# A change to a kernel

A Trainium2 kernel in Tile. Each change is traced through the code before it is run; then its result is given, and at the end why.

## The kernel

This version passes the check below. Parts that the changes do not touch are left out, as marked.

~~~python
from contextlib import ExitStack
import concourse.bass as bass
import concourse.tile as tile
from concourse import mybir
from concourse._compat import with_exitstack
from concourse.masks import make_identity
F32 = mybir.dt.float32
BF16 = mybir.dt.bfloat16
I32 = mybir.dt.int32
U16 = mybir.dt.uint16
AF = mybir.ActivationFunctionType
ALU = mybir.AluOpType
PSUM = bass.MemoryType.PSUM
DRAM = bass.MemoryType.DRAM
P = 128
EPS = 1e-5
GRP = 52
SUB = 4
RUNS = 4
RED = 8
# ... lines 21 to 39 left out
):
    nc = tc.nc
    N, D = x.shape
    H = w1aT.shape[1]
    E = src.shape[0]
    NT = E // P
# ... lines 46 to 48 left out
    RUN = NS // RUNS
    NPAD = NS - NT
    W = D + 2
    const = ctx.enter_context(tc.tile_pool(name="const", bufs=1))
    dram = ctx.enter_context(tc.tile_pool(name="dram", bufs=1, space=DRAM))
# ... lines 54 to 56 left out
    ep = by_edge.enter_context(tc.tile_pool(name="edge", bufs=1))
# ... lines 58 to 63 left out
    iota_i = const.tile([P, P], I32, name="iota_i")
    nc.gpsimd.iota(iota_i, pattern=[[1, P]], base=0, channel_multiplier=0)
    iota = const.tile([P, P], F32, name="iota")
    nc.vector.tensor_copy(iota, iota_i)
    diff_i = const.tile([P, P], I32, name="diff_i")
    nc.gpsimd.iota(diff_i, pattern=[[1, P]], base=0, channel_multiplier=-1)
    before = const.tile([P, P], F32, name="before")
    nc.vector.tensor_scalar(before, diff_i, 0.0, None, op0=ALU.is_gt)
    ones = const.tile([P, P], F32, name="ones")
# ... lines 73 to 94 left out
        nc.scalar.dma_start(t, bass.AP(tensor=ap.tensor, offset=ap.offset, ap=[[0, P], [1, ap.shape[0]]]))
# ... lines 96 to 102 left out
    ahead = 2
# ... lines 104 to 121 left out
    hi = ep.tile([P, NT], BF16, name="hi")
# ... lines 123 to 134 left out
        nc.vector.scalar_tensor_tensor(idx, a, float(NS), b, op0=ALU.mult, op1=ALU.add)
    with tc.tile_pool(name="sort", bufs=1) as sp, tc.tile_pool(name="sort_ps", bufs=1, space=PSUM) as spp:
# ... lines 137 to 143 left out
        cnt = sp.tile([P, NB], F32, name="cnt")
# ... lines 145 to 149 left out
        ps = spp.tile([P, 2, NB], F32, name="cnt_ps")
# ... lines 151 to 158 left out
        tiles = sp.tile([P, NB], F32, name="tiles")
# ... lines 160 to 168 left out
        part_f = sp.tile([P, 1], F32, name="part_f")
        nc.vector.tensor_copy(part_f, part_i)
        nc.vector.tensor_scalar(lastidx, last, part_f, None, op0=ALU.add)
        pads = sp.tile([P, NB], F32, name="pads")
        nc.vector.scalar_tensor_tensor(pads, tiles, float(P), total, op0=ALU.mult, op1=ALU.subtract)
# ... lines 174 to 201 left out
    with (
        tc.tile_pool(name="slot", bufs=2) as slp,
        tc.tile_pool(name="slot1", bufs=1) as slp1,
        tc.tile_pool(name="orow", bufs=2) as op,
        tc.tile_pool(name="ew", bufs=3) as ew,
        tc.tile_pool(name="eps", bufs=2, space=PSUM) as eps_p,
# ... lines 208 to 210 left out
        state = {"i": 0}
# ... lines 212 to 215 left out
            slot = slp1.tile([P, n], F32, name="slot", padded_shape=[P, CH * GRP])
# ... lines 217 to 243 left out
            orow = op.tile([P, GRP, W], F32, name="orow")
# ... lines 245 to 292 left out
    with (
        tc.tile_pool(name="rd", bufs=3) as rp,
        tc.tile_pool(name="rd_ps", bufs=6, space=PSUM) as rpp,
    ):
        was = None
        for t0 in range(0, RUN, RED):
            rt = rp.tile([P, RUNS, RED, W], F32, name="rt")
            nc.sync.dma_start(rt, rows_v[:, :, t0 : t0 + RED, :])
            oh = rp.tile([P, RUNS, RED, P], F32, name="oh")
# ... lines 302 to 324 left out
    with (
        tc.tile_pool(name="node1", bufs=1) as n1,
        tc.tile_pool(name="nw", bufs=3) as nw,
        tc.tile_pool(name="nw_ps", bufs=2, space=PSUM) as nps,
    ):
        for b in range(NB):
            nc.gpsimd.indirect_dma_start(
                out=agg[:, b, :],
                out_offset=None,
# ... lines 334 to 377 left out
            st = nw.tile([P, SUB, 6], F32, name="st")
# ... lines 379 to 382 left out
        nc.scalar.activation(rstd, mv[:, :, 1], AF.Sqrt, bias=eps)
        nc.vector.reciprocal(rstd, rstd)
        for b in range(NB):
            nc.vector.tensor_scalar(
                y[:, b, :], y[:, b, :], mv[:, b, 0:1], rstd[:, b : b + 1], op0=ALU.subtract, op1=ALU.mult
            )
        nc.sync.dma_start(out[: NF * P].rearrange("(b p) f -> p b f", p=P), y[:, :NF, :])
        nc.sync.dma_start(out[NF * P :], y[:REM, NF, :])
# ... lines 391 to 408 stand in the diff
EARLY = 14
# ... lines 410 to 417 stand in the diff
@with_exitstack
def fast_path(
    ctx: ExitStack,
    tc: tile.TileContext,
# ... lines 422 to 440 left out
):
    nc = tc.nc
    D, N = xT.shape
    H = w1aT.shape[1]
    NT = srcT.shape[1]
    E = NT * P
    NB = N // P + 1
    NGR = NT // NG
    REM = N - (NB - 1) * P
    NE = len(EPOCHS)
    W = H + 2
# ... lines 452 to 458 stand in the diff
    class Epoch:
        pass
    class Step:
# ... lines 462 to 472 stand in the diff
    def low_of(b, n, first=0):
        _, mean, dev = edges_of(b, n, first)
        return max(0, int(mean - dev)) // P
# ... lines 476 to 482 stand in the diff
        return max(0, int(mean - dev)) * QUAD // P
    def own_of(b, nodes, k, lo, hi_):
        g = order[k]
        return max(
            0, min((g + hi_ / BLK) * N / NGR, b * P + nodes) - max((g + lo / BLK) * N / NGR, b * P)
        )
    epochs, at_blk = [], 0
    for e, n in enumerate(EPOCHS):
        ep_ = Epoch()
        ep_.first, ep_.end = at_blk, at_blk + n
        at_blk += n
        blks = range(ep_.first, ep_.end)
# ... lines 495 to 501 stand in the diff
        ep_.low = by_bin(low_of(0, n, ep_.first), low_of(NB - 1, n, ep_.first))
        ep_.steps, lo = [], by_bin(0, 0)
        for t in FULL if e == 0 else ():
            at = next(k for k in range(n) if low_of(0, k) >= t)
            hi_ = by_bin(t, low_of(NB - 1, at))
            ep_.steps.append(Step(ep_, at, lo, hi_))
            lo = hi_
        assert all(a <= b for a, b in zip(lo, ep_.low))
        ep_.steps.append(Step(ep_, ep_.end, lo, ep_.cap))
        epochs.append(ep_)
    steps = [st for ep_ in epochs for st in ep_.steps]
    qep = Epoch()
    qep.first, qep.end = JOIN_FROM, JOIN_TO
# ... lines 515 to 521 stand in the diff
    qep.steps, lo = [], by_bin(0, 0)
    for t in FULLQ:
        at = next(k for k in range(qep.end + 1) if quads_low(0, k) >= t)
        hi_ = by_bin(t, quads_low(NB - 1, at))
        qep.steps.append(Step(qep, at, lo, hi_))
        lo = hi_
    assert all(a <= b for a, b in zip(lo, qep.low))
# ... lines 529 to 535 stand in the diff
    PADT = max(c - l for ep_ in epochs[:BUFS] for c, l in zip(ep_.cap, ep_.low))
    PADT = max(PADT, max(c - l for c, l in zip(qep.cap, qep.low)))
    STRIDE = max(epochs[0].cap) * P
    for e, ep_ in enumerate(epochs[BUFS:]):
        assert all(a >= b for a, b in zip(epochs[e % BUFS].cap, ep_.cap))
    const = ctx.enter_context(tc.tile_pool(name="fconst", bufs=1))
    dram = ctx.enter_context(tc.tile_pool(name="fdram", bufs=1, space=DRAM))
    buffers = [dram.tile([NB * STRIDE, W], F32, name=f"rows{i}") for i in range(BUFS)]
    for e, ep_ in enumerate(epochs):
        ep_.rows = buffers[e % BUFS]
    qep.rows = dram.tile([(NQ + NREST) * QUAD, W], F32, name="quads")
# ... lines 547 to 549 left out
    ep = by_edge.enter_context(tc.tile_pool(name="fedge", bufs=1))
    base_i = const.tile([1, NGR], I32, name="base_i")
    nc.sync.dma_start(base_i, first.rearrange("(o g) -> o g", o=1))
    rt_all = ep.tile([P, READS, RD * W], F32, name="rt")
    rts = [rt_all[:, i, :].rearrange("p (t f) -> p t f", f=W) for i in range(READS)]
    def lent(i, n):
        return rt_all.rearrange("p i f -> p (i f)")[:, i : i + n]
# ... lines 557 to 568 left out
    w1x_t = const.tile([D + 1, H], F32, name="w1x_t")
# ... lines 570 to 572 left out
    mvs = const.tile([P, MV, H], F32, name="mv")
    nc.scalar.dma_start(mvs[:D], w1aT[D:, None, :].to_broadcast([D, MV, H]))
    mv = [mvs[:, i, :] for i in range(MV)]
# ... lines 576 to 586 stand in the diff
    part_i = const.tile([P, 1], I32, name="part_i")
    nc.gpsimd.iota(part_i, pattern=[[0, 1]], base=0, channel_multiplier=1)
    part_f = const.tile([P, 1], F32, name="part_f")
    nc.vector.tensor_copy(part_f, part_i)
    nc.gpsimd.memset(near[: D + 1], 1.0)
    for e, ep_ in enumerate(epochs):
        ep_.tot = const.tile([P, 2 * HALF], F32, name=f"tot{e}")
    win_i = const.tile([1, NGR], I32, name="win_i")
    nc.vector.tensor_scalar(win_i, base_i, float(N - WIN), None, op0=ALU.min)
    hi = ep.tile([P, NT], BF16, name="hi")
    lo = ep.tile([P, NT], BF16, name="lo")
    rowidx = ep.tile([P, RING * NG], I32, name="rowidx")
    def bins(c0, c1):
# ... lines 600 to 612 left out
    with (
        tc.tile_pool(name="orow", bufs=1) as op,
        tc.tile_pool(name="oh", bufs=3) as ohp,
        tc.tile_pool(name="node", bufs=4) as nodep,
        tc.tile_pool(name="cps", bufs=1, space=PSUM) as cpp,
        tc.tile_pool(name="slotp", bufs=1, space=PSUM) as slpp,
        tc.tile_pool(name="sps", bufs=2, space=PSUM) as spp,
        tc.tile_pool(name="hps", bufs=3, space=PSUM) as hp,
    ):
        by_slot = ctx.enter_context(ExitStack())
        rp = by_slot.enter_context(tc.tile_pool(name="rhs", bufs=1))
        slp = by_slot.enter_context(tc.tile_pool(name="slot", bufs=2))
        slp1 = by_slot.enter_context(tc.tile_pool(name="slot1", bufs=1))
        slm = by_slot.enter_context(tc.tile_pool(name="joinp", bufs=3))
        orows = [op.tile([P, BLK, W + 1], F32, name=f"orow{i}") for i in range(ROWS)]
        mrows = [
            shared[:, i * QUAD * W : (i + 1) * QUAD * W].rearrange("p (r f) -> p r f", f=W) for i in range(QROWS)
        ]
        join_oh = shared[:, QROWS * QUAD * W :][:, : JOIN * QUAD * P].rearrange("p (t q) -> p t q", t=JOIN)
        for r in orows:
            nc.gpsimd.memset(r[:, :, H], 1.0)
        rhss = [rp.tile([P, NG * P], F32, name=f"rhs{i}") for i in range(EDGES)]
        def edges(g):
            nc.sync.dma_start(rhss[g % EDGES][:D, :], edgeT[:, g * NG * P : (g + 1) * NG * P])
        dst_i = lent(2 * NT, NG * P)[:NGR].bitcast(I32)
        rel = lent(2 * NT + NG * P, NG * P // 2)[:NGR].bitcast(BF16)
# ... lines 639 to 657 left out
        def y_rows(b_lo, b_hi):
            for b0 in range(b_lo, b_hi, SUB):
                n = min(SUB, b_hi - b0)
                ps = hp.tile([P, SUB, H], F32, name="h_ps")
                for j in range(n):
                    b = b0 + j
                    nc.tensor.matmul(
                        ps[:, j, :], zT[: D + 1, b * P : (b + 1) * P], w1x_t, start=True, stop=True
                    )
                nc.scalar.copy(part[:, b0 : b0 + n, :H], ps[:, :n, :])
                if b0 + n == NB or (b0 + n) % (4 * SUB) == 0:
                    c0 = b0 // (4 * SUB) * (4 * SUB)
                    nc.scalar.dma_start(yv[:, c0 : b0 + n, :], part[:, c0 : b0 + n, :H])
# ... lines 671 to 693 stand in the diff
        nc.vector.scalar_tensor_tensor(
            before_w, diff_i, 0.0, eye_b, op0=ALU.is_gt, op1=ALU.add
        )
        state = {"rt": 0, "bad": 3}
# ... lines 698 to 705 stand in the diff
        none_b = const.tile([P, 2 * HALF], BF16, name="none_b")
        nc.vector.memset(none_b, 0.0)
        NBAD = 14 + 5 * NE + 2 * len(FULL) + 2 * len(FULLQ)
        bad = const.tile([P, NBAD], F32, name="bad")
        nc.vector.memset(bad, 0.0)
# ... lines 711 to 720 stand in the diff
                    quad_ramp[:, g, :], ramp, float(QUAD), BIG + g, op0=ALU.mult, op1=ALU.add
                )
# ... lines 723 to 734 stand in the diff
            )
            nc.vector.tensor_scalar(t, t, float(QUAD * NQ), None, op0=ALU.add)
        places = {}
        def place(lo, hi_):
            if (lo, hi_) not in places:
                places[lo, hi_] = const.tile([P, hi_ - lo], F32, name=f"place{lo}_{hi_}")
                for t0, n in tiles_of(lo, hi_):
                    at = slp.tile([P, 1], F32, name="at")
# ... lines 743 to 759 left out
        def wrong(tot, tiles, sign, pool):
            for b0, b1 in ((0, NB - 1), (NB - 1, NB)):
                if tiles[b0] > 0:
                    over = pool.tile([P, NB], F32, name="over")
                    nc.vector.tensor_scalar(
                        over[:, b0:b1], tot[:, b0:b1], float(tiles[b0] * P), None, op0=sign, op1=ALU.add,
                        accum_out=bad[:, state["bad"] :][:, :1],
                    )
                    state["bad"] += 1
        def tiles_of(lo, hi_):
            t0 = lo
            while t0 < hi_:
                n = -(-(hi_ - t0) // -(-(hi_ - t0) // RD))
                yield t0, n
                t0 += n
        hads = {}
# ... lines 776 to 827 stand in the diff
                v = ps[:, i, : HALF * t].rearrange("p (b t) -> p b t", t=t)
# ... lines 829 to 834 stand in the diff
            c0 = k * BLK
            at = (k - ep_.first) % SEG * BLK
            if at == 0:
                m = min(ep_.end - k, SEG) * BLK
                state["bin"] = slp1.tile([P, SEG * BLK], F32, name="bin_at")[:, :m]
# ... lines 840 to 846 stand in the diff
            nc.vector.tensor_reduce(
                row, v[:, :, :, :n].rearrange("p i b t -> p t i b"), axis=mybir.AxisListType.XY, op=ALU.max
            )
            def by_now(t):
                nc.vector.tensor_copy(t.rearrange("p (i b) -> p i b", i=2), v[:, :, :, n])
            nc.vector.scalar_tensor_tensor(
                rowidx[:, k % RING * BLK + j0 : (k % RING + 1) * BLK], row, BIG + STRIDE - 1,
                state["bin"][:, at + j0 : at + BLK], op0=ALU.min, op1=ALU.add,
# ... lines 855 to 865 left out
            if k + 1 == ep_.end:
                by_now(ep_.tot)
                unused(ep_)
                if (ep_.end - ep_.first) * BLK > 255:
                    most = slp.tile([P, 2 * HALF], F32, name="most")
                    nc.vector.tensor_scalar(
                        most, hads[k][:, :, n], 255.5, None, op0=ALU.is_gt, op1=ALU.add,
                        accum_out=bad[:, state["bad"] :][:, :1],
                    )
# ... lines 875 to 903 stand in the diff
                wrong(now, qep.low, ALU.is_gt, slp)
            for st in qep.steps[:-1]:
                if k + 1 == st.at:
                    now = slp1.tile([P, 2 * HALF], F32, name="full")
                    quads_now(now)
                    wrong(now, st.hi, ALU.is_lt, slp)
            if k + 1 == qep.end:
                quads_now(qtot)
                over = slp.tile([P, 1], F32, name="over_q")
                nc.vector.tensor_scalar(
                    over, most_q, float(QUAD * P), None, op0=ALU.is_gt, op1=ALU.add,
                    accum_out=bad[:, state["bad"] :][:, :1],
# ... lines 916 to 954 stand in the diff
                all_of = dst[g * NG * P : (g + 1) * NG * P].rearrange("(o e) -> o e", o=1)
                s = nc.sync.dma_start(rhs[D:, :].bitcast(I32), all_of.to_broadcast([WIN, NG * P]))
                edges(g)
                with tc.issue_after(s.ins):
                    w = nc.sync.value_load(win_i[0:1, g : g + 1], min_val=0, max_val=N - WIN)
                nc.sync.dma_start(near[:D, g, :], xT[:, bass.ds(w, WIN)])
                return rhs, None, mv[g % MV]
            edges(g)
            half = NG * P // 2
            rel = rhs[D:, :].bitcast(BF16).rearrange("p (h e) -> p h e", h=2)[:, :, half:]
            s = nc.sync.dma_start(
                rel, relt[g : g + 1, :].rearrange("o (h e) -> o h e", h=2).to_broadcast([WIN, 2, half])
            )
            with tc.issue_after(s.ins):
                w = nc.sync.value_load(win_i[0:1, g : g + 1], min_val=0, max_val=N - WIN)
# ... lines 970 to 977 stand in the diff
                    op=ALU.is_equal,
                )
                return
            nc.vector.tensor_tensor(
                rhs[D:, :].rearrange("p (h e) -> p h e", h=2), rel,
                in_win[D:, :, None].to_broadcast([WIN, 2, NG * P // 2]), op=ALU.is_equal,
            )
        def window(g):
            ps = hp.tile([P, H], F32, name="h_ps")
# ... lines 987 to 990 left out
        def hidden(k, parts):
            orow = orows[k % ROWS]
            rhs, _, m = made[k]
            for k0, n in parts:
                ps = hp.tile([P, SUB, H], F32, name="h_ps")
                for j in range(n):
                    c = k0 + j
                    done[k, c] = nc.tensor.matmul(
                        ps[:, j, :], rhs[:, c * P : (c + 1) * P], m, start=True, stop=True
                    ).ins.name
                nc.scalar.activation(orow[:, k0 : k0 + n, :H], ps[:, :n, :], AF.Relu)
# ... lines 1002 to 1032 stand in the diff
                    out=ep_.rows,
                    out_offset=bass.IndirectOffsetOnAxis(
                        ap=rowidx[:, k % RING * BLK + j : k % RING * BLK + j + 1], axis=0
                    ),
                    in_=orow[:, j, :W],
                    in_offset=None,
                )
                tc.declare_no_dep(s.ins, group=f"slots{e}", reason="each slot is written once")
# ... lines 1041 to 1043 left out
                later = (min(k + LEAD, NGR - 1), pace.get(j))
                if later in done:
                    tc.add_manual_dep(
                        s.ins, done[later],
                        mybir.DependencyInfo(mybir.DependencyClass.Sync, mybir.DependencyReason.DATA),
                        reason="first-layer rows are kept ahead of the scatters",
# ... lines 1050 to 1055 left out
                if k == EARLY and j == 0:
                    for c in cleared:
                        tc.add_manual_dep(
                            s.ins, c.name,
                            mybir.DependencyInfo(mybir.DependencyClass.Sync, mybir.DependencyReason.DATA),
                            reason="edges may have these slots",
                        )
        cleared, qcleared, scattered = [], [], {}
# ... lines 1064 to 1083 left out
        def read(k, st, b0, nb, t0, n):
            rt = rts[state["rt"] % READS][:, : nb * n, :]
            state["rt"] += 1
            v = rows_of(st.epoch)[b0 : b0 + nb, t0 * P : (t0 + n) * P, :]
            s = nc.sync.dma_start(
                rt.rearrange("p (b t) f -> p b (t f)", b=nb), v.rearrange("b (p t) f -> p b (t f)", p=P)
            )
            if st is not st.epoch.steps[-1]:
                for j in range(st.at, k + 1):
# ... lines 1093 to 1099 stand in the diff
                tc.add_manual_dep(
                    s.ins, scattered[t],
                    mybir.DependencyInfo(mybir.DependencyClass.Sync, mybir.DependencyReason.DATA),
                    reason="edges that may have these slots",
                )
            return rt
        def nodes_of(st, reads):
            ep_ = st.epoch
            res, at_tile = ohp.tile([P, TILES, P], F32, name="oh"), 0
            for b0, nb, t0, n, rt in reads:
                node = rt[:, :, H + 1]
                if ep_.masked and st is ep_.steps[-1] and t0 + n > ep_.low[b0]:
                    rest = int(b0 == NB - 1)
                    at = (0 if rest else b0 * (st.hi[b0] - st.lo[b0])) + t0 - st.lo[b0]
# ... lines 1114 to 1125 left out
        def summed(st, reads, oh, of_bin, bins=None):
# ... lines 1127 to 1149 left out
        def groups_of(st):
            res, bins_, tiles = [], 0, 0
            for b, nb, t0, n in reads_of(st):
                c = nb * (st.hi[b] - st.lo[b])
                if t0 == st.lo[b]:
                    if not res or bins_ + nb > SUMS or tiles + c > TILES:
                        res.append([])
                        bins_, tiles = 0, 0
                    bins_, tiles = bins_ + nb, tiles + c
# ... lines 1159 to 1179 left out
        def sum_first():
# ... lines 1181 to 1183 left out
            g.ps = spp.tile([P, SUMS, H + 1], F32, name="sum_ps")
# ... lines 1185 to 1198 left out
        epoch_of = [ep_ for ep_ in epochs for _ in range(ep_.end - ep_.first)]
# ... lines 1200 to 1232 left out
        in_order = ctx.enter_context(ExitStack())
        in_order.enter_context(
            tc.manual_schedule(
                engines={
                    mybir.EngineType.PE, mybir.EngineType.Activation, mybir.EngineType.DVE, mybir.EngineType.SP
                }
            )
        )
# ... lines 1241 to 1247 stand in the diff
            if k + 3 < NGR:
                made[k + 3] = group(k + 3)
            due = len(issued) + len(marked) + len(to_issue)
# ... lines 1251 to 1269 stand in the diff
                window(k + 2)
            if k == NEAR - 6:
                load_x()
                load_dst()
            if k + 2 < NGR:
                columns(k + 2)
                ahead = bins_of(k + 2)
            if joined(k - 1):
# ... lines 1278 to 1312 left out
            if 0 <= k - PRE < -(-NB // SUB):
                nodes_ahead((k - PRE) * SUB)
            if k in clears:
                clear(*clears[k])
            issue(k)
            g = sum_first() if due > 0 else None
            if k + 1 < NGR:
# ... lines 1320 to 1327 stand in the diff
                issue(k)
            if k >= LEAD:
                scatter(k - LEAD)
            for i in range(1, due):
# ... lines 1332 to 1351 left out
        with tc.tile_pool(name="nw", bufs=3) as nw:
# ... lines 1353 to 1383 left out
                    st = nw.tile([P, SUMS, 6], F32, name="st")
# ... lines 1385 to 1394 left out
                    off = nw.tile([P, SUMS], F32, name="off")
# ... lines 1396 to 1446 left out
def kernel(**inputs):
# ... lines 1448 to 1456 left out
    of = (np.asarray(order_of(src.size // (P * NG)))[:, None] * (P * NG) + np.arange(P * NG)).reshape(-1)
# ... lines 1458 to 1482 left out
    with tile.TileContext(nc) as tc:
        with tc.tile_pool(name="flag", bufs=1) as fp:
# ... lines 1485 to 1492 left out
~~~

## The check

Each version is built for the chip and then run in the instruction-level simulator with its race detector on. The run must end, and the outputs must be finite and agree with the reference within bounds. A version can fail by a data race, a semaphore race, a deadlock, NaN or inf, wrong values, a read of memory that it has not written, or a refusal by the build. The simulator fills memory that was never written with NaN and refuses most reads of bytes that still belong to an earlier tile. Tile gives a tile its slot at its first write; tiles of one tag take their slots in the order in which the code first writes them, while other ready work may be reordered; a deadlock over slots is found when the kernel is built.

## Change 1, to the kernel above

~~~diff
--- before.py
+++ after.py
@@ -391,18 +391,18 @@
 NG = 13
 WIN = 64
 STEP = 77
-EPOCHS = (104, 12, 4, 4)
+EPOCHS = (102, 14, 4, 4)
 NEAR = 8
 Y_AHEAD = 32
 HEAD = 117
-FULL = (4, 7, 10, 12, 15, 18)
+FULL = (5, 8, 10, 12, 14, 16)
 BIG = 2.0**20
 LATE = 4
 BUFS = 3
 RD = 6
 SUMS, TILES = 3, 12
 SEG = 9
-PRE = 14
+PRE = 100
 RING = 8
 ROWS, EDGES, READS = 5, 4, 9
 SPREAD = 4.8
@@ -410,8 +410,9 @@
 CLEAR = 4
 LEAD = 2
 JOIN, QUAD, QROWS = 3, 4, 3
-JOIN_FROM, JOIN_TO = 5, 104
-FULLQ = (2, 3, 5)
+JOIN_FROM, JOIN_TO = 5, 102
+TWICE_FROM, TWICE_TO, TWICE_ROWS = 8, 41, 5
+FULLQ = (4, 6, 7)
 FAR = -1000.0
 def order_of(ngr):
     return [i * STEP % ngr for i in range(ngr)]
@@ -452,7 +453,6 @@
     BLK = NG
     HALF = -(-NB // 2)
     T = BLK + 1
-    DIR = BLK - JOIN
     TJ = T + 1
     order = order_of(NGR)
     assert NT % NG == 0 and NGR == sum(EPOCHS) and HEAD % BLK == 0 and sorted(order) == list(range(NGR))
@@ -462,11 +462,17 @@
         def __init__(self, epoch, at, lo, hi):
             self.epoch, self.at, self.lo, self.hi = epoch, at, lo, hi
     def joined(k):
-        return JOIN_FROM <= k < JOIN_TO
+        if not JOIN_FROM <= k < JOIN_TO:
+            return 0
+        return 2 if TWICE_FROM <= k < TWICE_TO else 1
+    def direct(k):
+        return BLK - JOIN * joined(k)
+    join_at = [sum(joined(j) for j in range(k)) for k in range(NGR + 1)]
+    NJOIN = join_at[-1]
     def by_bin(of_bin, of_rest):
         return [of_bin] * (NB - 1) + [of_rest]
     def edges_of(b, n, first=0):
-        tiles = sum(DIR if joined(k) else BLK for k in range(first, first + n))
+        tiles = sum(direct(k) for k in range(first, first + n))
         nodes = min(N, (b + 1) * P) - b * P
         mean = tiles * P * nodes * (1 / N - 1 / E)
         return nodes, mean, SPREAD * mean**0.5
@@ -476,7 +482,7 @@
     def quads_of(b, n):
         nodes = min(N, (b + 1) * P) - b * P
         mean = JOIN * P * nodes * (1 / N - 1 / E)
-        n = sum(joined(k) for k in range(n))
+        n = join_at[n]
         return nodes, n * (mean + (QUAD - 1) / 2) / QUAD, SPREAD * (n * (mean + (QUAD * QUAD - 1) / 12)) ** 0.5 / QUAD
     def quads_low(b, n):
         _, mean, dev = quads_of(b, n)
@@ -495,7 +501,7 @@
         taken = order[ep_.first : ep_.end]
         def top_of(b):
             nodes, mean, dev = edges_of(b, n, ep_.first)
-            own = sum(own_of(b, nodes, k, JOIN if joined(k) else 0, BLK) for k in blks)
+            own = sum(own_of(b, nodes, k, JOIN * joined(k), BLK) for k in blks)
             rest = E % N if b == NB - 1 and NGR - 1 in taken else 0
             return -(-int(mean + own + rest + dev + 2 * SPREAD) // P)
         ep_.cap = by_bin(max(top_of(b) for b in range(NB - 1)), top_of(NB - 1))
@@ -515,7 +521,7 @@
     assert JOIN_TO == EPOCHS[0]
     def quads_top(b):
         nodes, mean, dev = quads_of(b, qep.end)
-        own = sum(own_of(b, nodes, k, 0, JOIN) for k in range(qep.first, qep.end))
+        own = sum(own_of(b, nodes, k, 0, JOIN * joined(k)) for k in range(qep.first, qep.end))
         return -(-int(mean + (own + 2 * SPREAD) / QUAD + dev + 1) * QUAD // P)
     qep.cap = by_bin(max(quads_top(b) for b in range(NB - 1)), quads_top(NB - 1))
     qep.low = by_bin(quads_low(0, qep.end), quads_low(NB - 1, qep.end))
@@ -529,7 +535,7 @@
     qep.steps.append(Step(qep, qep.end, lo, qep.cap))
     QSTRIDE = max(qep.cap) * P // QUAD
     NQ = NB * QSTRIDE
-    NREST = P * JOIN_TO
+    NREST = P * NJOIN
     for ep_ in epochs:
         ep_.name, ep_.masked, ep_.stride = "", True, None
     qep.name, qep.masked = "q", False
@@ -576,11 +582,12 @@
     zT = const.tile([P, NB * P], F32, name="zT")
     near = lent(2 * NT + NG * P * 3 // 2, NEAR * WIN).rearrange("p (g w) -> p g w", w=WIN)
     nc.vector.memset(zT[:D, N:], 0.0)
-    iota_i = const.tile([P, P], I32, name="iota_i")
+    spare = lent(2 * NT + NG * P * 3 // 2 + NEAR * WIN, 3 * P).rearrange("p (i q) -> p i q", i=3)
+    iota_i = spare[:, 0, :].bitcast(I32)
     nc.gpsimd.iota(iota_i, pattern=[[1, P]], base=0, channel_multiplier=0)
-    diff_i = const.tile([P, P], I32, name="diff_i")
+    diff_i = spare[:, 1, :].bitcast(I32)
     nc.gpsimd.iota(diff_i, pattern=[[1, P]], base=0, channel_multiplier=-1)
-    eye_b = const.tile([P, P], F32, name="eye_b")
+    eye_b = spare[:, 2, :]
     nc.vector.tensor_scalar(eye_b, diff_i, 0.0, BIG, op0=ALU.is_equal, op1=ALU.mult)
     ones = const.tile([P, P], F32, name="ones")
     nc.vector.memset(ones, 1.0)
@@ -671,23 +678,27 @@
         steady = cpp.tile([P, 512], F32, name="ramp")
         ramp = steady[:, :P]
         nc.vector.tensor_copy(ramp, iota_i)
+        from_win = const.tile([P, 1], F32, name="from_win")
+        nc.vector.tensor_scalar(from_win, part_f, -1.0, float(D), op0=ALU.mult, op1=ALU.add)
         in_win = steady[:, P : P + 1]
         nc.vector.tensor_scalar(in_win, part_f, float(-D), None, op0=ALU.add)
         words = steady[:, P + 2 : P + 2 + HALF * TJ]
         on = words.bitcast(BF16)
-        def starts_at(joint):
-            if joint:
+        def starts_at(joints):
+            if joints:
+                d = BLK - JOIN * joints
                 nc.vector.memset(words, 1.0 + 0x3F80 * 2.0**-23)
                 v = words.rearrange("p (b t) -> p b t", t=TJ)
-                for w in (0, TJ - 2):
-                    nc.vector.memset(v[:, :, w], 1.0)
-                for w in (DIR // 2, TJ // 2):
-                    nc.vector.memset(v.bitcast(I32)[:, :, w], 0x3F80)
+                for c in (0, d + 1, TJ, TJ + d + 1):
+                    if c % 2 == 0:
+                        nc.vector.memset(v[:, :, c // 2], 1.0)
+                    else:
+                        nc.vector.memset(v.bitcast(I32)[:, :, c // 2], 0x3F80)
             else:
                 v = words[:, : HALF * T]
                 nc.vector.memset(v, 1.0 + 0x3F80 * 2.0**-23)
                 nc.vector.memset(v.rearrange("p (b t) -> p b t", t=T // 2)[:, :, 0], 1.0)
-        starts_at(False)
+        starts_at(0)
         one_w = const.tile([P, P], BF16, name="one_w")
         nc.vector.memset(one_w, 1.0)
         before_w = const.tile([P, P], BF16, name="before_w")
@@ -698,8 +709,9 @@
         bins(0, HEAD)
         cnt = slpp.tile([P, 2, 512], F32, name="cnt_ps")
         near_f = cnt[:, 1, 448 : 448 + NEAR]
-        z_ps = steady[:, P + 2 + HALF * TJ :][:, :JOIN]
-        assert DIR % 2 == 0 and DIR + JOIN == BLK == 13
+        z_ps = steady[:, P + 2 + HALF * TJ :][:, : 2 * JOIN]
+        of_first = cnt[:, :, HALF * TJ : HALF * TJ + HALF]
+        assert T % 2 == 0 and TJ % 2 == 1
         nc.vector.tensor_scalar(
             near_f[D:, :], near_i[D:, :], float(N - WIN), in_win[D:, :], op0=ALU.min, op1=ALU.add
         )
@@ -711,10 +723,10 @@
         early = const.tile([P, 2 * HALF], F32, name="early")
         quad_ramp = const.tile([P, QUAD, P], F32, name="quad_ramp")
         cumq = const.tile([P, 2 * HALF], F32, name="cumq")
-        bases = [const.tile([P, 2 * HALF + 2], F32, name=f"bases{i}") for i in range(2)]
+        bases = const.tile([P, 2, 2 * HALF + 1], F32, name="bases")
         most_q = const.tile([P, 1], F32, name="most_q")
-        qplace = const.tile([P, JOIN_TO], F32, name="qplace")
-        qidx = const.tile([P, JOIN_TO], I32, name="qidx")
+        qplace = const.tile([P, 2], F32, name="qplace")
+        qidx = const.tile([P, NJOIN], I32, name="qidx")
         def join_consts():
             for g in range(QUAD):
                 nc.vector.tensor_scalar(
@@ -723,12 +735,10 @@
             nc.vector.tensor_scalar(
                 cumq, ramp[:, : 2 * HALF], float(QUAD * QSTRIDE), float(-QUAD * NQ), op0=ALU.mult, op1=ALU.add
             )
-            for t in bases:
-                nc.vector.memset(t, 0.0)
+            nc.vector.memset(bases, 0.0)
             nc.vector.memset(most_q, 0.0)
-            at = slp.tile([P, 1], F32, name="at")
-            nc.vector.tensor_scalar(at, part_f, float(NQ), None, op0=ALU.add)
-            nc.vector.tensor_scalar(qplace, ramp[:, :JOIN_TO], float(P), at, op0=ALU.mult, op1=ALU.add)
+            for i in range(2):
+                nc.vector.tensor_scalar(qplace[:, i : i + 1], part_f, float(NQ + i * P), None, op0=ALU.add)
         def quads_now(t):
             nc.vector.scalar_tensor_tensor(
                 t, ramp[:, : 2 * HALF], float(-QUAD * QSTRIDE), cumq, op0=ALU.mult, op1=ALU.add
@@ -776,52 +786,41 @@
         def bins_of(k):
             ep_ = epoch_of[k]
             c0 = k * BLK
-            if joined(k):
-                return bins_joined(k, ep_, c0)
-            if k == JOIN_TO:
-                starts_at(False)
-            oh = slp.tile([P, 2 * HALF * T], BF16, name="bins", padded_shape=[P, 2 * HALF * TJ])
-            had = slp.tile([P, 2 * HALF * T], BF16, name="had", padded_shape=[P, 2 * HALF * TJ])
-            by_bin = oh.rearrange("p (b t) -> p b t", t=T)
-            was = none_b if k == ep_.first else state["had"][:, :, BLK]
-            nc.vector.tensor_tensor(by_bin[:, :, 0], was, on[:, : 2 * HALF * T].rearrange("p (b t) -> p b t", t=T)[:, :, 1], op=ALU.mult)
-            nc.vector.tensor_tensor(
-                by_bin[:, :, 1:],
-                ramp[:, : 2 * HALF, None].to_broadcast([P, 2 * HALF, BLK]),
-                hi[:, None, c0 : c0 + BLK].to_broadcast([P, 2 * HALF, BLK]),
-                op=ALU.is_equal,
-            )
-            nc.vector.tensor_tensor_scan(had, on[:, : 2 * HALF * T], oh, 0.0, op0=ALU.mult, op1=ALU.add)
-            oh, had = (v.rearrange("p (b t) -> p b t", t=T) for v in (oh, had))
-            state["had"] = hads[k] = had
-            return oh, had
-        def bins_joined(k, ep_, c0):
-            oh = slp.tile([P, 2 * HALF * TJ], BF16, name="bins")
-            had = slp.tile([P, 2 * HALF * TJ], BF16, name="had")
-            by_bin = oh.rearrange("p (b t) -> p b t", t=TJ)
-            if k == JOIN_FROM:
-                starts_at(True)
-            one = on.rearrange("p (b t) -> p b t", t=TJ)[:, :, 1]
-            if joined(k - 1):
-                nc.vector.tensor_tensor(
-                    by_bin[:, :, 0 : DIR + 2 : DIR + 1], state["had"][:, :, DIR : DIR + 2],
-                    one[:, :, None].to_broadcast([P, 2 * HALF, 2]), op=ALU.mult,
-                )
-            else:
-                nc.vector.tensor_tensor(by_bin[:, :, 0], state["had"][:, :, BLK], one, op=ALU.mult)
-                nc.vector.memset(by_bin[:, :, DIR + 1], 0.0)
-            for t0, c, n in ((1, c0 + JOIN, DIR), (DIR + 2, c0, JOIN)):
+            oh = ohs.pop(k)
+            if joined(k) != joined(k - 1):
+                starts_at(joined(k))
+            t = TJ if joined(k) else T
+            had = slp.tile([P, 2 * HALF * t], BF16, name="had", padded_shape=[P, 2 * HALF * TJ])
+            by_bin = oh.rearrange("p (b t) -> p b t", t=t)
+            d = direct(k)
+            for t0, c, n in ((1, c0 + BLK - d, d), (d + 2, c0, BLK - d)):
+                if n == 0:
+                    continue
                 nc.vector.tensor_tensor(
                     by_bin[:, :, t0 : t0 + n],
                     ramp[:, : 2 * HALF, None].to_broadcast([P, 2 * HALF, n]),
                     hi[:, None, c : c + n].to_broadcast([P, 2 * HALF, n]),
                     op=ALU.is_equal,
                 )
-            nc.vector.tensor_tensor_scan(had, on, oh, 0.0, op0=ALU.mult, op1=ALU.add)
-            oh, had = (v.rearrange("p (b t) -> p b t", t=TJ) for v in (oh, had))
-            state["had"] = hads[k] = had
+            nc.vector.tensor_tensor_scan(had, on[:, : 2 * HALF * t], oh, 0.0, op0=ALU.mult, op1=ALU.add)
+            oh, had = (v.rearrange("p (b t) -> p b t", t=t) for v in (oh, had))
+            hads[k] = had
             return oh, had
-        def counts_of(oh, had):
+        ohs = {}
+        def carried(k):
+            t, d = (TJ if joined(k) else T), direct(k)
+            oh = ohs[k] = slp.tile([P, 2 * HALF * t], BF16, name="bins", padded_shape=[P, 2 * HALF * TJ])
+            by_bin = oh.rearrange("p (b t) -> p b t", t=t)
+            if k == epoch_of[k].first:
+                nc.scalar.copy(by_bin[:, :, 0], none_b)
+            elif joined(k) and joined(k - 1) == joined(k):
+                nc.scalar.copy(by_bin[:, :, 0 : d + 2 : d + 1], hads[k - 1][:, :, d : d + 2])
+                return
+            else:
+                nc.scalar.copy(by_bin[:, :, 0], hads[k - 1][:, :, direct(k - 1)])
+            if joined(k):
+                nc.scalar.copy(by_bin[:, :, d + 1], none_b)
+        def counts_of(k, oh, had):
             t = oh.shape[2]
             ps = cnt
             for i in range(2):
@@ -829,6 +828,8 @@
                 b = slice(i * HALF, (i + 1) * HALF)
                 nc.tensor.matmul(v, one_w, had[:, b, :], start=True, stop=False)
                 nc.tensor.matmul(v[:, :, : t - 1], before_w, oh[:, b, 1:], start=False, stop=True)
+                if joined(k) == 2:
+                    nc.tensor.matmul(of_first[:, i, :], one_w, had[:, b, direct(k) + 1 + JOIN], start=True, stop=True)
             return ps
         def slots(k, ps):
             ep_ = epoch_of[k]
@@ -840,7 +841,7 @@
                 nc.vector.tensor_scalar(
                     state["bin"], hi[:, c0 : c0 + m], float(STRIDE), -BIG, op0=ALU.mult, op1=ALU.add
                 )
-            t, j0 = (TJ, JOIN) if joined(k) else (T, 0)
+            t, j0 = (TJ if joined(k) else T), JOIN * joined(k)
             n = BLK - j0
             v = ps[:, :, : HALF * t].rearrange("p i (b t) -> p i b t", t=t)
             row = slp.tile([P, T], F32, name="row")[:, :n]
@@ -875,29 +876,44 @@
                     state["bad"] += 1
         offs, qtot = {}, const.tile([P, 2 * HALF], F32, name="qtot")
         def quads(k, v):
-            base = bases[k % 2]
-            of_bin = v[:, :, :, TJ - 1]
-            n_i = slp1.tile([P, 2 * HALF], I32, name="n_i")
-            nc.vector.tensor_scalar(
-                n_i.rearrange("p (i b) -> p i b", i=2), of_bin, float(QUAD - 1), None, op0=ALU.add
-            )
-            nc.vector.tensor_scalar(n_i, n_i, 512 - QUAD, None, op0=ALU.bitwise_and)
-            nc.vector.tensor_tensor_scan(
-                base[:, 1 : 2 * HALF + 1], ones[:, : 2 * HALF], n_i, 0.0, op0=ALU.mult, op1=ALU.add
-            )
-            at = slp1.tile([P, 2, HALF, JOIN], F32, name="at_q")
-            nc.vector.tensor_tensor(
-                at, v[:, :, :, DIR + 1 : DIR + 1 + JOIN],
-                base[:, : 2 * HALF].rearrange("p (i b) -> p i b", i=2)[:, :, :, None].to_broadcast([P, 2, HALF, JOIN]),
-                op=ALU.add,
-            )
-            nc.vector.tensor_reduce(z_ps, at.rearrange("p i b t -> p t i b"), axis=mybir.AxisListType.XY, op=ALU.max)
-            off = offs[k] = slm.tile([P, 2 * HALF], F32, name="off_q")
-            nc.vector.scalar_tensor_tensor(
-                off, base[:, : 2 * HALF], float(QUAD * P * k), cumq, op0=ALU.add, op1=ALU.subtract
-            )
-            nc.vector.tensor_tensor(cumq, n_i, cumq, op=ALU.add)
-            nc.vector.tensor_max(most_q, most_q, base[:, 2 * HALF : 2 * HALF + 1])
+            d, g = direct(k), joined(k)
+            of_all = v[:, :, :, TJ - 1]
+            n_i = slp1.tile([P, 2, 2, HALF], I32, name="n_i")
+            nc.vector.tensor_scalar(n_i[:, 0], of_all if g == 1 else of_first, float(QUAD - 1), None, op0=ALU.add)
+            if g == 2:
+                nc.vector.scalar_tensor_tensor(
+                    n_i[:, 1], of_all, float(2 * (QUAD - 1)), n_i[:, 0], op0=ALU.add, op1=ALU.subtract
+                )
+            n_i = n_i.rearrange("p g i b -> p g (i b)")
+            nc.vector.tensor_scalar(n_i[:, :g], n_i[:, :g], 512 - QUAD, None, op0=ALU.bitwise_and)
+            for i in range(g):
+                nc.vector.tensor_tensor_scan(
+                    bases[:, i, 1:], ones[:, : 2 * HALF], n_i[:, i], 0.0, op0=ALU.mult, op1=ALU.add
+                )
+            for i in range(g):
+                off = offs[k, i] = slm.tile([P, 2 * HALF], F32, name="off_q")
+                nc.vector.scalar_tensor_tensor(
+                    off, bases[:, i, : 2 * HALF], float(QUAD * P * (join_at[k] + i)), cumq, op0=ALU.add, op1=ALU.subtract
+                )
+                nc.vector.tensor_tensor(cumq, n_i[:, i], cumq, op=ALU.add)
+                nc.vector.tensor_max(most_q, most_q, bases[:, i, 2 * HALF :])
+            if g == 2:
+                b1 = bases[:, 1, : 2 * HALF].rearrange("p (i b) -> p i b", i=2)
+                nc.vector.tensor_tensor(b1, b1, of_first, op=ALU.subtract)
+            at = slp1.tile([P, 2, HALF, 2 * JOIN], F32, name="at_q")
+            for i in range(g):
+                of = slice(i * JOIN, (i + 1) * JOIN)
+                nc.vector.tensor_tensor(
+                    at[:, :, :, of], v[:, :, :, d + 1 : d + 1 + g * JOIN][:, :, :, of],
+                    bases[:, i, : 2 * HALF].rearrange("p (i b) -> p i b", i=2)[:, :, :, None].to_broadcast(
+                        [P, 2, HALF, JOIN]
+                    ),
+                    op=ALU.add,
+                )
+            nc.vector.tensor_reduce(
+                z_ps[:, : g * JOIN], at[:, :, :, : g * JOIN].rearrange("p i b t -> p t i b"),
+                axis=mybir.AxisListType.XY, op=ALU.max,
+            )
             if k + 1 == EARLY:
                 now = slp1.tile([P, 2 * HALF], F32, name="full")
                 quads_now(now)
@@ -916,39 +932,52 @@
                 )
                 state["bad"] += 1
         joins = {}
-        def join_marks(k):
-            m = joins[k] = join_oh
+        def join_marks(k, i):
+            m = joins[k, i] = (
+                ohp.tile([P, TILES, P], F32, name="oh").rearrange("p t n -> p (t n)").rearrange("p (t q) -> p t q", t=JOIN)
+                if i else join_oh
+            )
             nc.vector.tensor_tensor(
                 m, quad_ramp.rearrange("p g q -> p (g q)")[:, None, :].to_broadcast([P, JOIN, QUAD * P]),
-                z_ps[:, :, None].to_broadcast([P, JOIN, QUAD * P]), op=ALU.is_equal,
-            )
-        def join(k):
-            orow, mrow, m = orows[k % ROWS], mrows[k % QROWS], joins.pop(k)
-            of = slm.tile([P, 1], F32, name="of_q")
+                z_ps[:, i * JOIN : (i + 1) * JOIN, None].to_broadcast([P, JOIN, QUAD * P]), op=ALU.is_equal,
+            )
+        def mrow_of(k, i):
+            q = join_at[k] + i
+            if not join_at[TWICE_FROM] <= q < join_at[TWICE_TO]:
+                return mrows[q % QROWS]
+            q %= QROWS + TWICE_ROWS
+            if q < QROWS:
+                return mrows[q]
+            return rt_all[:, READS - 1 - (q - QROWS), : QUAD * W].rearrange("p (r f) -> p r f", f=W)
+        def join(k, i):
+            orow, mrow, m = orows[k % ROWS], mrow_of(k, i), joins.pop((k, i))
+            of = ofs[k, i] = slm.tile([P, 1], F32, name="of_q")
             for g0 in range(0, QUAD, 2):
                 ps = hp.tile([P, 2, W + 1], F32, name="h_ps")
-                for i in range(2):
-                    w = W + 1 if g0 + i == 0 else W
+                for j in range(2):
+                    w = W + 1 if g0 + j == 0 else W
                     for t in range(JOIN):
                         nc.tensor.matmul(
-                            ps[:, i, :w], m[:, t, (g0 + i) * P : (g0 + i + 1) * P], orow[:, t, :w],
+                            ps[:, j, :w], m[:, t, (g0 + j) * P : (g0 + j + 1) * P], orow[:, i * JOIN + t, :w],
                             start=t == 0, stop=t == JOIN - 1,
                         )
                 nc.scalar.copy(mrow[:, g0 : g0 + 2, :], ps[:, :, :W])
                 if g0 == 0:
                     nc.scalar.copy(of, ps[:, 0, W:])
-            ofs[k] = of
         ofs = {}
         def join_places(k):
-            s = slm.tile([P, 1], F32, name="s_q")
+            g, q = joined(k), join_at[k]
+            s = slm.tile([P, 2], F32, name="s_q")[:, :g]
             hit = slp1.tile([P, 2 * HALF], F32, name="hit_q")
-            nc.vector.scalar_tensor_tensor(
-                hit, ramp[:, 1 : 2 * HALF + 1], ofs.pop(k), offs.pop(k), op0=ALU.is_equal, op1=ALU.mult, accum_out=s
-            )
+            for i in range(g):
+                nc.vector.scalar_tensor_tensor(
+                    hit, ramp[:, 1 : 2 * HALF + 1], ofs.pop((k, i)), offs.pop((k, i)), op0=ALU.is_equal, op1=ALU.mult,
+                    accum_out=s[:, i : i + 1],
+                )
+            nc.vector.scalar_tensor_tensor(s, s, -1.0 / QUAD, qplace[:, :g], op0=ALU.mult, op1=ALU.add)
             nc.vector.tensor_scalar(
-                s, s, -1.0 / QUAD, qplace[:, k : k + 1], op0=ALU.mult, op1=ALU.add
-            )
-            nc.vector.tensor_scalar(qidx[:, k : k + 1], s, float(NQ + NREST - 1), None, op0=ALU.min)
+                qidx[:, q : q + g], s, float(P * q), float(NQ + NREST - 1), op0=ALU.add, op1=ALU.min
+            )
         def group(g):
             rhs = rhss[g % EDGES]
             if g < NEAR:
@@ -970,8 +999,17 @@
             m = mv[g % MV]
             nc.sync.dma_start(m[D:, :], ytab[bass.ds(w, WIN), :])
             return rhs, rel, m
-        def columns(g):
+        def columns(g, part_of=0):
             rhs, rel, _ = made[g]
+            if g >= NEAR and joined(g) == 2:
+                of_win = rhs[D:, :].rearrange("p (h e) -> p h e", h=2)
+                if part_of == 0:
+                    nc.scalar.activation(of_win, rel, AF.Square, bias=from_win[D:, :])
+                else:
+                    nc.scalar.activation(rhs[D:, :], rhs[D:, :], AF.Relu, bias=ones[D:, :1], scale=-1.0)
+                return
+            if part_of:
+                return
             if g < NEAR:
                 nc.vector.tensor_tensor(
                     rhs[D:, :], rhs[D:, :].bitcast(I32), near_f[D:, g : g + 1].to_broadcast([WIN, NG * P]),
@@ -1002,31 +1040,32 @@
         def scatter(k):
             ep_ = epoch_of[k]
             e, orow = epochs.index(ep_), orows[k % ROWS]
-            j0 = JOIN if joined(k) else 0
-            if joined(k):
+            j0 = JOIN * joined(k)
+            for i in range(joined(k)):
+                q = join_at[k] + i
                 s = nc.gpsimd.indirect_dma_start(
                     out=qep.rows.rearrange("(q r) f -> q (r f)", r=QUAD),
-                    out_offset=bass.IndirectOffsetOnAxis(ap=qidx[:, k : k + 1], axis=0),
-                    in_=mrows[k % QROWS].rearrange("p r f -> p (r f)"),
+                    out_offset=bass.IndirectOffsetOnAxis(ap=qidx[:, q : q + 1], axis=0),
+                    in_=mrow_of(k, i).rearrange("p r f -> p (r f)"),
                     in_offset=None,
                 )
                 tc.declare_no_dep(s.ins, group="qslots", reason="each slot is written once")
                 tc.add_to_no_dep_group("qslots", s.ins)
                 tc.add_to_no_dep_group(f"qblock{k}", s.ins)
-                scattered["q", k] = s.ins.name
+                scattered["q", k, i] = s.ins.name
                 if k < EARLY:
                     tc.declare_no_dep(s.ins, group="qcleared", reason="no edge has these slots yet")
-                if k == EARLY:
+                if k == EARLY and i == 0:
                     for c in qcleared:
                         tc.add_manual_dep(
                             s.ins, c.name,
                             mybir.DependencyInfo(mybir.DependencyClass.Sync, mybir.DependencyReason.DATA),
                             reason="edges may have these slots",
                         )
-                for i, st in enumerate(qep.steps[:-1]):
+                for j, st in enumerate(qep.steps[:-1]):
                     if st.at <= k:
-                        tc.declare_no_dep(s.ins, group=f"qreads{i}", reason="later edges have later slots")
-            pace = {j0: 9, 7: BLK - 1}
+                        tc.declare_no_dep(s.ins, group=f"qreads{j}", reason="later edges have later slots")
+            pace = {j0: 9, 7 if j0 < 6 else 9: BLK - 1}
             for j in range(j0, BLK):
                 t = k * BLK + j
                 s = nc.gpsimd.indirect_dma_start(
@@ -1093,7 +1132,7 @@
                     tc.declare_no_dep(s.ins, group=f"{st.epoch.name}block{j}", reason="later edges have later slots")
                 tc.add_to_no_dep_group(f"{st.epoch.name}reads{st.epoch.steps.index(st)}", s.ins)
             blks = range(max(st.at - 1 - LEAD, st.epoch.first), st.at)
-            of = [t for b in blks for t in ([*range(b * BLK, (b + 1) * BLK)] if st.epoch.masked else [("q", b)])]
+            of = [t for b in blks for t in ([*range(b * BLK, (b + 1) * BLK)] if st.epoch.masked else [("q", b, 0), ("q", b, 1)])]
             for t in of:
                 if t not in scattered:
                     continue
@@ -1241,7 +1280,8 @@
         for g in range(3):
             made[g] = group(g)
         window(0)
-        counts = counts_of(*bins_of(0))
+        carried(0)
+        counts = counts_of(0, *bins_of(0))
         columns(0)
         slots(0, counts)
         for k, ep_ in enumerate(epoch_of):
@@ -1251,19 +1291,24 @@
             to_issue += groups_at[k]
             nc.scalar.copy(orows[k % ROWS][:, :, H + 1], lo[:, k * BLK : (k + 1) * BLK])
             if joined(k):
+                n = JOIN * joined(k)
                 nc.scalar.activation(
-                    orows[k % ROWS][:, :JOIN, H + 2], hi[:, k * BLK : k * BLK + JOIN], AF.Identity, bias=ones[:, :1]
-                )
-                join_marks(k)
+                    orows[k % ROWS][:, :n, H + 2], hi[:, k * BLK : k * BLK + n], AF.Identity, bias=ones[:, :1]
+                )
+            for i in range(joined(k)):
+                join_marks(k, i)
             if k == 1:
                 join_consts()
             if k == 0:
                 hidden(k, ((0, 4), (4, 3), (7, 3), (10, 3)))
                 window(1)
                 columns(1)
+                carried(1)
                 ahead = bins_of(1)
             if k + 1 < NGR:
-                counts = counts_of(*ahead)
+                counts = counts_of(k + 1, *ahead)
+            if k + 2 < NGR:
+                carried(k + 2)
             if k > 0:
                 hidden(k, ((0, 4), (4, 3), (7, 3)))
             if k + 2 < NEAR:
@@ -1320,8 +1365,12 @@
                 slots(k + 1, counts)
             if k > 0:
                 hidden(k, ((10, 3),))
-            if joined(k):
-                join(k)
+            for i in range(joined(k)):
+                join(k, i)
+                if i == 0 and k + 2 < NGR:
+                    columns(k + 2, 1)
+            if not joined(k) and k + 2 < NGR:
+                columns(k + 2, 1)
             made.pop(k)
             if g:
                 sum_rest(g)
~~~

### Trace

1. Hunks in order.
- Constants: EPOCHS (102, 14, 4, 4), FULL, PRE 100, JOIN_TO 102, new TWICE_FROM/TO 8/41 and TWICE_ROWS 5, FULLQ.
- `joined` returns 0, 1 or 2; `direct` and `join_at` are added; the size estimates follow them.
- `iota_i`, `diff_i`, `eye_b` move into lent bytes of `rt_all`.
- `starts_at(joints)` writes reset marks in `words` (PSUM `steady`); `z_ps` grows to 6 columns; `of_first` is new in `cnt`.
- `bases`, `qplace`, `qidx` are reshaped.
- `bins_of` is merged, and the carry moves to ScalarE in `carried` (tags "bins", "had" in `slp`).
- `counts_of` adds two matmuls. `quads` handles up to two joins (`off_q` in `slm`, `n_i` and `at_q` in `slp1`).
- `join_marks`, `mrow_of`, `join`, `join_places` are indexed by (k, i); extra rows lie in `rt_all` and extra marks in tag "oh".
- `columns` gains ScalarE halves for twice-joined groups.
- `scatter`, `read` and the main loop follow.

2. Constants. NGR = 102+14+4+4 = 124, as before. `joined` is 0 for k<5, 1 for 5..7, 2 for 8..40, 1 for 41..101, then 0. So join_at[8] = 3, join_at[41] = 69, NJOIN = 130. `direct` is 13, 10 or 7. N is not printed; 124·1664 = 206336 edges and the PSUM widths suit N near 6250, giving HALF = 25, taken as an estimate only. Epoch 0 then has 65+30+231+610 = 936 direct tiles, mean about 2379 edges a bin and a lower bound of 16 tiles, which meets FULL's last 16. For quads the bound is about 7, which meets FULLQ's 7. The printed assertions appear to hold.

3. Lent bytes. With RD·W = 780 (H = 128) `rt_all` has 7020 words. `spare` starts at 2·1612+2496+512 = 6232 and ends at 6616, so it fits and lies after `near`. Its three views are written by the `iota` and `tensor_scalar` lines before `ramp` and `before_w` read them. Closed.

4. Reset marks. For two joins d = 7 and c = 0, 8, 15, 23 touch words 0, 4, 7, 11. For one join, c = 0, 11, 15, 26 touch words 0, 5, 7, 13, the four that the old code wrote. An even index needs low half 0, which 1.0 (0x3F800000) gives; an odd one needs high half 0, which 0x3F80 gives. No word is hit twice. Closed.

5. PSUM columns. `z_ps` starts at 130+375 = 505 and takes 6, ending at 511 of 512. `of_first` is 375..399 of each bank of `cnt`, below `near_f` at 448. Does its `start=True` destroy the sums in v? The Trainium skill's PSUM page says that flag clears written-bits over the bank, not data, and the v group has had its `stop=True` matmul. Nothing accumulates there later without a new start. Closed.

6. Carry. At iteration k, `carried(k + 2)` reads `hads[k + 1]`, made by `bins_of(k + 1)` one iteration earlier; iteration 0 calls `carried(1)` after `bins_of(0)`. For two joins columns 0 and 8 are carries, 1..7 direct, 9..14 joint, 15 in all. Column d+1 starts from `none_b`, so the joint carry stays zero. At k = 102, `epoch_of[k].first` takes the `none_b` branch. The tag "bins" has two slots: when `carried(k+2)` writes, `counts_of(k+1)` already stands before it, and the tile of k is done. Closed.

7. Quads arithmetic. `of_first` sums had column d+1+3, the end of the first three joint tiles. n_i[:, 1] = of_all + 6 − (of_first + 3), so the second count plus 3, as the first. Each such instruction has one PSUM tensor input. Closed for values.

8. Tiles of `off_q`. `slm` is opened with `bufs=3` and the diff does not alter it. The line `off = offs[k, i] = slm.tile([P, 2 * HALF], F32, name="off_q")` runs g times per group, and the tile is last read in `join_places(k)` by `offs.pop((k, i))`. How many are live at once?

The reader cannot precede `join(k)`, because it also does `ofs.pop((k, i))`, and `ofs[k, i]` is set in `join`. In iteration k the loop prints `slots(k + 1, counts)` first, then `hidden(k, ((10, 3),))`, then `join(k, i)`. So `join_places(k)` is coded after `slots(k + 1)`; the `if joined(k - 1):` branch of iteration k+1 suits it.

The call of `quads` is in a left-out line, but its argument `v` is built inside `slots`. Its output `z_ps`, a single buffer, is read by `join_marks(k)` at the start of iteration k. So `quads(k + 1)` must follow those marks and be complete before iteration k+1's marks. That agrees with a call from `slots(k + 1)`.

9. Hand run of the slots.
- Iteration 6: `slots(7)` makes off(7,0); off(6,0) is still live. Two live.
- Iteration 7: `join_places(6)` frees off(6,0). `slots(8)` makes off(8,0) and off(8,1), with off(7,0) live. Three live, which fits.
- Iteration 8: `join_places(7)` frees off(7,0). `slots(9)` then makes off(9,0) in the third slot. off(9,1) wants a fourth, while off(8,0) and off(8,1) wait for `join_places(8)`.

Can VectorE run `join_places(8)` first? The loop is inside `tc.manual_schedule` whose engines include `mybir.EngineType.DVE`, so VectorE keeps the coded order, and `join_places(8)` comes after `join(8)`, itself after `slots(9)`. The write of off(9,1) waits for a release that follows it on its own queue. off(9,0) cannot free either: its reader is later still. This is a cycle.

Could both i share one tile? Each pass calls `slm.tile` anew under one name, hence one tag. In the passing kernel one tile per group left two live against three slots.

10. Other `slm` tags. `of_q` also has two per group: ofs(k,0), ofs(k,1) are made in `join(k)` and read in `join_places(k)` before `join(k+1)`. Two live, fits. `s_q` is local. Closed.

11. Extra rows. q = 3..68 turns over 8 buffers; q = 3 takes rt slot 8, q = 7 slot 4, and q = 69 returns to mrows[0], last used by q = 64. The first tile step has low bound 5 near k = 38 by the estimate, and reads start at rt slot 0 if the counter is untouched. Whether a read reaches slots 4..8 before the scatter of k = 40 depends on left-out pacing lines; left open.

12. ScalarE columns. `Square` with bias `from_win` gives (rel − j)², and `Relu` of 1 − that gives the one-hot for integer rel. Output word e at byte 4e stays at or behind input byte 1664+2e within each half. `join_marks` for i = 1 takes an "oh" tile of 12·128 = 1536 = 3·512 words. Closed.

13. The lasting finding is step 9: four live `off_q` tiles against three slots, on every schedule that keeps VectorE in coded order. It is met at build time, before any values. The open point in step 11 would only show when run. The forecast is a slot deadlock found when the kernel is built; what could overturn it is a left-out line that places `quads` elsewhere.

Verdict before the run: it deadlocks (chance of passing: 8 in 100).

### Result

The version deadlocked.

~~~text
DeadlockException: Deadlock detected!
Tile off_q_1234 (needed by I-1235, InstTensorScalarPtr from kernel.py::895) is waiting for a slot of tag 'off_q' (without tag= or offset=, a tile's tag is its name) of pool 'joinp' (bufs=3); all of that tag's slots are held by off_q_1097, off_q_1101, off_q_1230.
If the tiles on a line above must be live at the same time, raise bufs= for their tag or give some of them another tag.
  line 1532, in kernel: with tile.TileContext(nc) as tc:
~~~

## Trying a fix

Step 9 found this: the waiting off_q_1234 is its off(9,1), and the holders off_q_1097, off_q_1101 and off_q_1230 are off(8,0), off(8,1) and off(9,0). Pool 'joinp' with bufs=3 must supply a fourth slot.

~~~diff
--- before.py
+++ after.py
@@ -631,5 +631,5 @@
         slp = by_slot.enter_context(tc.tile_pool(name="slot", bufs=2))
         slp1 = by_slot.enter_context(tc.tile_pool(name="slot1", bufs=1))
-        slm = by_slot.enter_context(tc.tile_pool(name="joinp", bufs=3))
+        slm = by_slot.enter_context(tc.tile_pool(name="joinp", bufs=4))
         orows = [op.tile([P, BLK, W + 1], F32, name=f"orow{i}") for i in range(ROWS)]
         mrows = [
~~~

Two groups of at most two joins overlap, so four `off_q` slots cover the peak, and `join_places(k)` likely frees a pair before `slots(k + 2)`. The pool grows by one small slot for each of its three tags, a few hundred bytes a partition beside the 1536 that moving three constants frees. The risks are faults hidden so far: three slots of tag "oh" in `ohp`, or reads of `rt_all` that meet the extra rows. Chance of passing: 77 in 100.

The patched version stopped with an error in the simulator.

~~~text
ValueError: indirect scatter repeats destination indices within one instruction (index: positions) {14: [0, 1]} with different data: trn2 keeps one unpredictable writer; destination indices must be unique within an indirect DMA
~~~

### A second try, on top of the first

The run shows the slot deadlock gone; a fault it hid now appears. One scatter repeats index 14 at positions 0 and 1. In `quads`, `nc.vector.tensor_tensor(b1, b1, of_first, op=ALU.subtract)`, new in the change, also alters `bases[:, 1, 0]`. The scan rewrites only `bases[:, i, 1:]`, and `join_consts` clears column 0 once. From group 9 on, bin 0 of the second join starts at minus the earlier `of_first` values. Its index, p - base/QUAD + earlier quads, gets a fraction when that base is no multiple of 4: 13.5 and 14.5 would likely both round to 14. Its ranks in `at` shift too. A repair must supply zero in that column before `off` reads it; clearing at each call leaves the needed subtraction whole.

~~~diff
--- before.py
+++ after.py
@@ -886,4 +886,5 @@
                 )
             n_i = n_i.rearrange("p g i b -> p g (i b)")
+            nc.vector.memset(bases[:, 1, :1], 0.0)
             nc.vector.tensor_scalar(n_i[:, :g], n_i[:, :g], 512 - QUAD, None, op0=ALU.bitwise_and)
             for i in range(g):
~~~

With column 0 zero again, bin 0 starts at rank 0 in each second join, so its offsets are whole quads and its rows get distinct indices. VectorE keeps coded order, so the clear stands after the last reads and before `off`. It takes no new space. What remains is hidden risk: the rows lent from `rt_all` beside the reads, the scatter dependencies, and the bound checks, none of which the two runs have shown to pass. Chance of passing: 80 in 100.

The patched version passed the check.

The pass confirms the fourth slot and the cleared column together, though not on a chip. It does not show that index 14 arose by the rounding named, and the first try's release point for the pair rests on left-out lines. The patch cures both faults and keeps the double joins; it gives up one more slot per tag of `joinp`. The clear also runs for single-join groups, where nothing reads `bases[:, 1]`.

## Why change 1 failed

First fault: a tile waits until a slot of its tag is free, as the first message says. Before the change each group made one `off_q`, so two live tiles fitted in three slots. A release that stands behind the blocked write on VectorE, which `tc.manual_schedule` keeps in coded order, can never come.

Second fault: an indirect DMA needs unique destination indices, as the second message says and the Trainium skill's page "DMA: Bandwidth & Descriptors" also states. A buffer whose first column is cleared only once keeps that zero only while nothing else writes the column. Before the change the code printed for `quads` wrote only `base[:, 1 : 2 * HALF + 1]` and put its sums into `at`, so column 0 stayed zero.

On a chip. The build stops while the instructions are being ordered, so no program exists and nothing reaches a chip.

The trace in hindsight. The forecast was right about the first failure. Step 9 decided it; steps 8 and 9 rested on the left-out calls of `quads` and `join_places`, and the message's three holders bear out four tiles against three slots.

Step 7's "Closed for values" is false. It checked the counts but not where `b1` starts, and the second run stopped on repeated indices. With column 0 of `bases[:, 1]` cleared as well, the patched version passed.

Step 6's "one iteration earlier" fails at k = 0: `bins_of(1)` stands in that same iteration.

Step 11's doubt bore on neither failure: the patched version leaves those lines as they are and passed the check.

To carry over. When a change makes a loop body allocate a tag twice per group, recount the tiles live between the first write and the last read across overlapping groups against `bufs`. When a buffer that is kept across groups becomes an in-place target, check that every column which the in-place write changes, and which the next group reads, is rewritten or restored before that read.
